# A change to a kernel

A Trainium2 kernel in raw Bass. Each change is traced through the code before it is run; then its result is given, and at the end why.

## The inputs

From the reference program:

~~~python
kernel_name = 'mk_adj_resnorm_d1_adj_r2_33b9d9'
_drawn_inputs = setup_inputs
def setup_inputs(seed: int=0):
    np.random.seed(seed)
    _w = jnp.asarray
    def _rec_inputs():
        import jax
        import jax.numpy as jnp
        _gk = jax.random.key(seed)
        x = -0.0001538 + 1 * jax.random.normal(jax.random.fold_in(_gk, 1), (16, 512, 384), jnp.float32)
        _a = jax.random.bernoulli(jax.random.fold_in(_gk, 2), 0.03125, (16, 512, 512))
        _a = jnp.logical_or(_a, jnp.swapaxes(_a, -1, -2))
        _a = jnp.logical_or(_a, jnp.eye(512, dtype=bool))
        _af = _a.astype(jnp.float32)
        _af = _af * jax.random.uniform(jax.random.fold_in(_gk, 3), (16, 512, 512), jnp.float32, 0.05, 4.42607)
        adj = _af
        return (x, adj)
    x, adj = _rec_inputs()
    def _L0_gnn_setup():
        import jax, jax.numpy as jnp
        import numpy as np
        NUM_HEADS = 12
        HIDDEN = 384
        HEAD = HIDDEN // NUM_HEADS
        SCALE = HIDDEN ** (-0.5)
        key = jax.random.key(seed)
        ks = jax.random.split(key, 8)
        B, N = (16, 256)
        std = HIDDEN ** (-0.5)
        return {'x': jax.random.normal(ks[0], (B, N, HIDDEN), dtype=jnp.float32), 'encoding_bias': jax.random.normal(ks[1], (B, N, N), dtype=jnp.float32), 'Wq': jax.random.normal(ks[2], (HIDDEN, HIDDEN), dtype=jnp.float32) * std, 'Wk': jax.random.normal(ks[3], (HIDDEN, HIDDEN), dtype=jnp.float32) * std, 'Wv': jax.random.normal(ks[4], (HIDDEN, HIDDEN), dtype=jnp.float32) * std, 'bv': jax.random.normal(ks[5], (HIDDEN,), dtype=jnp.float32) * 0.01, 'Wo': jax.random.normal(ks[6], (HIDDEN, HIDDEN), dtype=jnp.float32) * std, 'bo': jax.random.normal(ks[7], (HIDDEN,), dtype=jnp.float32) * 0.01}
    _L0_gnn_all = _L0_gnn_setup()
    _L0_gnn_in = {k: v for k, v in _L0_gnn_all.items() if k in ('Wq', 'Wk', 'Wv', 'bv', 'Wo', 'bo')}
    del _L0_gnn_all
    return {'x': x, 'adj': adj, 'L0_gnn_Wq': _L0_gnn_in['Wq'], 'L0_gnn_Wk': _L0_gnn_in['Wk'], 'L0_gnn_Wv': _L0_gnn_in['Wv'], 'L0_gnn_bv': _L0_gnn_in['bv'], 'L0_gnn_Wo': _L0_gnn_in['Wo'], 'L0_gnn_bo': _L0_gnn_in['bo']}
def setup_inputs(seed=0):
    import zlib
    import numpy as np
    out = dict(_drawn_inputs(seed))
    spreads = {}
    factors = {'L0_gnn_bv': 5.148, 'L0_gnn_bo': 5.682}
    for name, (base, spread) in spreads.items():
        noise = np.random.default_rng([zlib.crc32(name.encode()), seed]).standard_normal(out[name].shape)
        drawn = base * np.exp(spread * noise) if base else spread * noise
        out[name] = jnp.asarray(drawn.astype(out[name].dtype))
    for name, factor in factors.items():
        out[name] = (out[name] * factor).astype(out[name].dtype)
    return out
~~~

## The kernel

This version passes the check below. Parts that the changes do not touch are left out, as marked.

~~~python
from contextlib import ExitStack
import concourse.bass as bass
from concourse import mybir
F32 = mybir.dt.float32
F32R = mybir.dt.float32r
ALU = mybir.AluOpType
ACT = mybir.ActivationFunctionType
AX = mybir.AxisListType
B, N, D = 16, 512, 384
HEADS = 12
HD = D // HEADS
P = 128
SCALE = float(D) ** -0.5
EPS = 1e-5
BIG = 3.0e38
G = D // P
A = P // HD
NT = N // P
HALVES = 2
PER_HALF = NT // HALVES
UNITS = G * HALVES * A * PER_HALF
UNITS_G = UNITS // G
UNITS_H = UNITS_G // HALVES
NHALF = G * HALVES
HN = N // HALVES
BLOCKS = 3
STACK_DMAS = BLOCKS * 2 * A
SLOTS = 3
# ... lines 29 to 47 stand in the diff
    return not (first and rel < 0) and not (last and rel > 0)
def unit(u):
    g, r = divmod(u, UNITS_G)
# ... lines 51 to 71 stand in the diff
        engine.wait_ge(semaphore, count)
def wait_apart(engine, semaphore, count, carried, met):
    count = worked_out(engine, count)
    engine.wait_ge(carried, met)
    engine.wait_ge(semaphore, count)
def worked_out(engine, count):
    return count if isinstance(count, int) else engine.to_reg(count)
def vector_evacs(b, u):
    return b * len(VECTOR_UNITS) + sum(v <= u for v in VECTOR_UNITS) - (
        sum(v > UNITS + u for v in VECTOR_UNITS) if u < 0 else 0)
def scalar_evacs(b, u):
    scalar_units = [v for v in range(UNITS) if v not in VECTOR_UNITS]
    return b * len(scalar_units) + sum(v <= u for v in scalar_units) - (
        sum(v > UNITS + u for v in scalar_units) if u < 0 else 0)
def build(nc, x, adj, wq, wk, wv, bv, wo, bo, out):
    with ExitStack() as ctx:
        def sb(name, shape, dt=F32):
            return ctx.enter_context(nc.sbuf_tensor(name, shape, dt))
        def bank(name):
            return ctx.enter_context(nc.psum_tensor(name, [P, N], F32))
# ... lines 92 to 95 left out
        bv_rows, bo_rows = sb("bv_rows", [P, D]), sb("bo_rows", [P, D])
        w_hi, w_lo = sb("w_hi", [P, 4, G, D], F32R), sb("w_lo", [P, 4, G, D], F32R)
        x_rows = sb("x_rows", [P, NT, D])
        resid = sb("resid", [P, NT, D])
        xt_hi, xt_lo = sb("xt_hi", [P, G, N], F32R), sb("xt_lo", [P, G, N], F32R)
        kt_hi, kt_lo = sb("kt_hi", [P, 2, N], F32R), sb("kt_lo", [P, 2, N], F32R)
        qt_hi, qt_lo = sb("qt_hi", [P, 2, N], F32R), sb("qt_lo", [P, 2, N], F32R)
        k_stack = sb("k_stack", [BLOCKS * HD, G, A, N], F32R)
        q_stack = sb("q_stack", [BLOCKS * HD, G, A, N], F32R)
        adj_rows = sb("adj_rows", [P, NT, N])
        v_rows = sb("v_rows", [P, NT, D])
        neg_a = sb("neg_a", [P, SLOTS, N])
        p_rows = sb("p_rows", [P, SLOTS, N])
        pt = sb("pt", [P, 2, A * NT * HN])
        o_cols = sb("o_cols", [P, N])
        ot_hi, ot_lo = sb("ot_hi", [P, G, N], F32R), sb("ot_lo", [P, G, N], F32R)
        y = sb("y", [P, 2, D])
        neg_max, row_sum = sb("neg_max", [P, UNITS]), sb("row_sum", [P, UNITS])
        k_sum = sb("k_sum", [P, G])
        k_sum_heads = sb("k_sum_heads", [P, P], F32R)
        lin_next, lin = sb("lin_next", [P, UNITS]), sb("lin", [P, UNITS])
        adj_sum = sb("adj_sum", [P, NT])
# ... lines 118 to 120 left out
        recip_heads = sb("recip_heads", [P, UNITS_G, HD])
# ... lines 122 to 125 left out
        o_bank = bank("o_bank")
        chunk_banks = [bank(f"chunk_bank{i}") for i in range(BANKS)]
        w_loaded, bias_loaded, x_loaded, resid_loaded = map(sem, ("w_loaded", "bias_loaded", "x_loaded", "resid_loaded"))
        adj_loaded = [sem(f"adj_loaded{t}") for t in range(NT)]
        stack_loaded = [sem(f"stack_loaded{g}") for g in range(G)]
        stored = [sem(f"stored{i}") for i in range(2)]
        ident_ready, mask_cleared, mask_ready = sem("ident_ready"), sem("mask_cleared"), sem("mask_ready")
        w_turned, w_hi_ready, w_lo_ready = sem("w_turned"), sem("w_hi_ready"), sem("w_lo_ready")
        x_turned, x_hi_ready, x_lo_ready = sem("x_turned"), sem("x_hi_ready"), sem("x_lo_ready")
        kq_done, kq_hi_ready, kq_lo_ready = sem("kq_done"), sem("kq_hi_ready"), sem("kq_lo_ready")
        k_sum_ready, lin_done, lin_read = sem("k_sum_ready"), sem("lin_done"), sem("lin_read")
        v_done, v_ready = sem("v_done"), sem("v_ready")
        scores_done, max_done, exp_done = sem("scores_done"), sem("max_done"), sem("exp_done")
        turned, pt_by_vector, pt_by_scalar = sem("turned"), sem("pt_by_vector"), sem("pt_by_scalar")
        pv_done, adj_summed, lin_moved, stats = sem("pv_done"), sem("adj_summed"), sem("lin_moved"), sem("stats")
        recip_ready, r_done, r_ready = sem("recip_ready"), sem("r_done"), sem("r_ready")
        o_ready, o_hi_ready, o_lo_ready = sem("o_ready"), sem("o_hi_ready"), sem("o_lo_ready")
        norm_scalars = sem("norm_scalars")
        proj_done, norm_step, y_ready, resid_ready = sem("proj_done"), sem("norm_step"), sem("y_ready"), sem("resid_ready")
# ... lines 145 to 154 stand in the diff
                return u, 0
            return (None, 0) if last else (u - UNITS, 1)
        block = ctx.enter_context(nc.Block())
        def bodies(engine, body, last_part):
            body(0, True, False)
            with engine.Fori(1, B - 1) as b:
                body(b, False, False)
            body(B - 1, False, True)
            last_part()
        @block.sync
        def _(sp):
            def load_x(b):
                wait(sp, x_turned, G * b)
                sp.dma_start(x_rows[:, :, :], x[bass.ds(b, 1)].rearrange("o (t p) d -> p (o t) d", p=P)).then_inc(x_loaded, 16)
            def load_adj(b, t):
                sp.dma_start(adj_rows[:, t, :], adj[bass.ds(b, 1), t * P:(t + 1) * P, :].rearrange("o p n -> p (o n)")).then_inc(adj_loaded[t], 16)
            def load_resid(b):
                stores = worked_out(sp, 16 * (NT // 2) * b)
                wait(sp, norm_step, 4 * NT * b)
                for slot in stored:
                    wait(sp, slot, stores)
                sp.dma_start(resid[:, :, :], x[bass.ds(b, 1)].rearrange("o (t p) d -> p (o t) d", p=P)).then_inc(resid_loaded, 16)
            def stack(b, g):
                parts_made = worked_out(sp, 2 * G * b + 2 * g + 2)
                wait(sp, scores_done, UNITS * (b - 1) + UNITS_G * (g + 1))
                sp.wait_ge(kq_lo_ready, parts_made)
                for a in range(A):
                    own = slice(HD * a, HD * a + HD)
                    for to, parts in ((k_stack, (kt_hi, kt_lo, kt_hi)), (q_stack, (qt_hi, qt_hi, qt_lo))):
                        for j, part in enumerate(parts):
                            sp.dma_start(to[HD * j:HD * j + HD, g, a, :].bitcast(F32), part[own, g % 2, :].bitcast(F32)).then_inc(stack_loaded[g], 16)
            def store(b, t):
                sp.wait_ge(y_ready, NT * b + t + 1)
                sp.dma_start(out[bass.ds(b, 1), t * P:(t + 1) * P, :].rearrange("o p d -> p (o d)"), y[:, t % 2, :]).then_inc(stored[t % 2], 16)
            for w, src in enumerate((wq, wk, wv, wo)):
                sp.dma_start(w_rows[:, w, :, :], src.rearrange("(t p) i -> p t i", p=P)).then_inc(w_loaded, 16)
            load_x(0)
            for rows, src in ((bv_rows, bv), (bo_rows, bo)):
                sp.dma_start(rows[:, :], src.rearrange("(o d) -> o d", o=1).broadcast_to([P, D])).then_inc(bias_loaded, 16)
            for t in range(NT):
                load_adj(0, t)
            for g in range(G):
                stack(0, g)
# ... lines 198 to 209 stand in the diff
                        for n2 in range(PER_HALF):
                            load_adj(b + 1, half * PER_HALF + n2)
                    stack(b + 1, 2)
            def last_part():
                for t in range(NT):
                    store(B - 1, t)
                for slot in stored:
                    sp.wait_ge(slot, 16 * NT // 2 * B)
            bodies(sp, body, last_part)
        @block.gpsimd
        def _(pool):
            nc.gpsimd.memset(ident[:, :], 0.0).then_inc(mask_cleared, 1)
            nc.gpsimd.memset(head_mask[:, :], 0.0).then_inc(mask_cleared, 1)
# ... lines 223 to 227 left out
            for a in range(A):
                own = slice(HD * a, HD * a + HD)
                if a:
                    pool.wait_ge(mask_ready, a)
                nc.gpsimd.memset(head_mask[own, own], 1.0).then_inc(mask_ready, 1)
            def add_bias(b):
                pool.wait_ge(resid_loaded, 16 * (b + 1))
                nc.gpsimd.tensor_tensor(resid[:, :, :], resid[:, :, :], bo_rows[:, :].unsqueeze(1).broadcast_to([P, NT, D]),
                                        ALU.add).then_inc(resid_ready, 1)
            def spread(b, g):
                wait(pool, r_done, G * b + g)
                wait_apart(pool, stats, 6 * (G * b + g + 1), bias_loaded, 32)
                nc.gpsimd.tensor_copy(recip_heads[:, :, :], recip_live[:, :].unsqueeze(2).broadcast_to([P, UNITS_G, HD])).then_inc(recip_ready, 1)
            def low_part(b, g):
                pool.wait_ge(o_hi_ready, G * b + g + 1)
                nc.gpsimd.tensor_tensor(ot_lo[:, g, :], o_cols[:, :], ot_hi[:, g, :].bitcast(F32), ALU.subtract).then_inc(o_lo_ready, 1)
            def normalise(b, t):
                slot = t % 2
                wait_apart(pool, norm_step, 4 * (NT * b + t + 1), bias_loaded, 32)
                nc.gpsimd.tensor_scalar(neg_mean[:, slot, :], mv[:, slot, 0:1], -1.0, 0.0, ALU.mult, ALU.add).then_inc(norm_scalars, 1)
                nc.gpsimd.tensor_tensor(rstd[:, slot, :], variance[:, slot, :], minus_half[:, :], ALU.pow).then_inc(norm_scalars, 1)
                wait_apart(pool, norm_scalars, 2 * (NT * b + t + 1), bias_loaded, 32)
                nc.gpsimd.tensor_scalar(y[:, slot, :], y[:, slot, :], neg_mean[:, slot, :], rstd[:, slot, :], ALU.add, ALU.mult).then_inc(y_ready, 1)
            pool.wait_ge(mask_ready, A)
            pool.wait_ge(bias_loaded, 32)
            def body(b, first, last):
# ... lines 254 to 265 stand in the diff
                for t in range(NT):
                    normalise(B - 1, t)
            bodies(pool, body, last_part)
        @block.tensor
        def _(pe):
            def turn_w(i, bank):
                w, t = divmod(i, G)
                for s in range(G):
                    last = pe.transpose(bank[:, s * P:(s + 1) * P], w_rows[:, w, s, t * P:(t + 1) * P], ident[:, :])
                last.then_inc(w_turned, 1)
            def turn_x(b, t, bank):
                pe.wait_ge(x_loaded, 16 * (b + 1))
# ... lines 278 to 295 stand in the diff
                for t in range(NT):
                    rows = slice(t * P, (t + 1) * P)
# ... lines 298 to 308 stand in the diff
                    last = pe.transpose(bank[:, t * P:(t + 1) * P], recip_heads[:, t * A:(t + 1) * A, :].rearrange("p a d -> p (a d)"), ident[:, :])
                last.then_inc(r_done, 1)
            def scores(b, u):
                g, half, a, n2, t = unit(u)
                if u % UNITS_G == 0:
                    pe.wait_ge(stack_loaded[g], 16 * STACK_DMAS * (b + 1))
                wait(pe, max_done, UNITS * b + u - 1)
                pe.matmul(score_bank[u % 2][:, :], q_stack[:, g, a, t * P:(t + 1) * P], k_stack[:, g, a, :],
                          start=True, stop=True).then_inc(scores_done, 1)
            def turn_p(b, u):
                pe.wait_ge(exp_done, UNITS * b + u + 1)
                if (u - 2) % UNITS in VECTOR_UNITS:
                    wait(pe, pt_by_vector, vector_evacs(b, u - 2))
                else:
                    wait(pe, pt_by_scalar, scalar_evacs(b, u - 2))
# ... lines 324 to 357 stand in the diff
                if chunk is not None:
                    kind, index, b = chunk
                    pe.wait_ge(*{
                        "w": (w_lo_ready, index + 1),
                        "x": (x_lo_ready, G * b + index + 1),
                        "k": (kq_lo_ready, 2 * G * b + 2 * index + 1),
                        "q": (kq_lo_ready, 2 * G * b + 2 * index + 2),
                        "lin": (lin_read, G * b + index + 1),
                        "v": (v_ready, NT * b + index + 1),
                        "o": (norm_step, 4 * (NT * b + index) + 1),
                        "r": (r_ready, G * b + index + 1),
# ... lines 369 to 379 stand in the diff
                for s in range(UNITS):
# ... lines 381 to 397 stand in the diff
            def exponential(b, u):
                act.wait_ge(max_done, UNITS * b + u + 1)
# ... lines 400 to 406 stand in the diff
                    nc.scalar.activation(w_hi[:, w, t, :], bank[:, 0:D], ACT.Copy, scale=SCALE if w == 0 else 1.0).then_inc(w_hi_ready, 1)
                if kind == "x":
                    act.wait_ge(x_turned, G * b + index + 1)
                    nc.scalar.activation(xt_hi[:, index, :], bank[:, :], ACT.Copy).then_inc(x_hi_ready, 1)
                if kind in ("k", "q"):
                    act.wait_ge(kq_done, 2 * G * b + 2 * index + 1 + (kind == "q"))
                    if kind == "k":
                        wait(act, stack_loaded[{0: 2, 1: 1, 2: 0}[index]], 16 * STACK_DMAS * (b + (index == 2)))
                        nc.scalar.activation(kt_hi[:, index % 2, :], bank[:, :], ACT.Copy, accum_out=k_sum[:, index:index + 1]).then_inc(kq_hi_ready, 1)
                    else:
                        nc.scalar.activation(qt_hi[:, index % 2, :], bank[:, :], ACT.Copy).then_inc(kq_hi_ready, 1)
                if kind == "r":
                    act.wait_ge(r_done, G * b + index + 1)
                    wait(act, o_lo_ready, G * b + index)
                    nc.scalar.activation(o_cols[:, :], bank[:, :], ACT.Copy).then_inc(r_ready, 1)
            def round_o(b, g):
                act.wait_ge(o_ready, G * b + g + 1)
                if g == 0:
                    wait(act, proj_done, NT * b)
                nc.scalar.activation(ot_hi[:, g, :], o_cols[:, :], ACT.Copy).then_inc(o_hi_ready, 1)
            def take_pt(b, u):
                g, half, a, n2, t = unit(u)
                h = g * HALVES + half
                act.wait_ge(turned, UNITS * b + u + 1)
# ... lines 431 to 438 stand in the diff
                for s in range(UNITS):
                    u, rel = ahead(s, AHEAD, last)
                    if u is not None:
# ... lines 442 to 454 stand in the diff
        def _(dve):
            def row_max(b, u):
                g, half, a, n2, t = unit(u)
                if u in (0, 1, UNITS_H, UNITS_H + 1):
                    dve.wait_ge(adj_loaded[t], 16 * (b + 1))
                wait(dve, exp_done, UNITS * b + u + 1 - SLOTS)
                wait_apart(dve, scores_done, UNITS * b + u + 1, adj_loaded[t], 16)
                nc.vector.tensor_tensor_reduce(neg_a[:, u % SLOTS, :], score_bank[u % 2][:, :], adj_rows[:, t, :], -1.0, BIG,
                                               ALU.add, ALU.min, neg_max[:, u:u + 1]).then_inc(max_done, 1)
            def chunk(b, kind, index, bank):
                if kind == "w":
                    w, t = divmod(index, G)
                    dve.wait_ge(w_hi_ready, index + 1)
                    nc.vector.scalar_tensor_tensor(w_lo[:, w, t, :], bank[:, 0:D], SCALE if w == 0 else 1.0,
                                                   w_hi[:, w, t, :].bitcast(F32), ALU.mult, ALU.subtract).then_inc(w_lo_ready, 1)
                if kind == "x":
                    dve.wait_ge(x_hi_ready, G * b + index + 1)
                    nc.vector.tensor_tensor(xt_lo[:, index, :], bank[:, :], xt_hi[:, index, :].bitcast(F32), ALU.subtract).then_inc(x_lo_ready, 1)
                if kind in ("k", "q"):
# ... lines 474 to 479 stand in the diff
                    dve.wait_ge(lin_done, G * b + index + 1)
                    of_heads = bank[:, :].rearrange("p (h n a d) -> p h a n d", h=HALVES, n=PER_HALF, a=A)[:, :, :, :, 0]
                    nc.vector.tensor_copy(lin_next[:, index * UNITS_G:(index + 1) * UNITS_G].rearrange("p (h a n) -> p h a n", h=HALVES, a=A),
                                          of_heads).then_inc(lin_read, 1)
                if kind == "v":
                    dve.wait_ge(v_done, NT * b + index + 1)
                    nc.vector.tensor_tensor(v_rows[:, index, :], bank[:, 0:D], bv_rows[:, :], ALU.add).then_inc(v_ready, 1)
                if kind == "o":
                    residual_norm(b, index, bank)
            def residual_norm(b, t, bank):
                done = 4 * (NT * b + t)
                slot = t % 2
                dve.wait_ge(proj_done, NT * b + t + 1)
                dve.wait_ge(resid_ready, b + 1)
                if t >= 2:
                    dve.wait_ge(stored[slot], 16 * (NT // 2 * b + t // 2))
                nc.vector.tensor_tensor(y[:, slot, :], bank[:, 0:D], resid[:, t, :], ALU.add).then_inc(norm_step, 1)
                dve.wait_ge(norm_step, done + 1)
                nc.vector.bn_stats(bn[:, slot, :], y[:, slot, :]).then_inc(norm_step, 1)
                wait_apart(dve, norm_step, done + 2, norm_step, 1)
                nc.vector.bn_aggr(mv[:, slot, :], bn[:, slot, :]).then_inc(norm_step, 1)
                dve.wait_ge(norm_step, done + 3)
                nc.vector.tensor_scalar(variance[:, slot, :], mv[:, slot, 1:2], EPS, None, ALU.add).then_inc(norm_step, 1)
            def sum_adj(b, half):
                nc.vector.tensor_reduce(adj_sum[:, half * PER_HALF:(half + 1) * PER_HALF],
                                        adj_rows[:, half * PER_HALF:(half + 1) * PER_HALF, :], AX.X, ALU.add).then_inc(adj_summed, 1)
            def move_lin(b):
                dve.wait_ge(lin_read, G * (b + 1))
                nc.vector.tensor_copy(lin[:, :], lin_next[:, :]).then_inc(lin_moved, 1)
            def reciprocals(b, g):
                cols = slice(g * UNITS_G, (g + 1) * UNITS_G)
                done = 6 * (G * b + g)
                def heads(ap):
                    return ap.rearrange("p (h a n) -> p h a n", h=HALVES, a=A)
                dve.wait_ge(exp_done, UNITS * b + (g + 1) * UNITS_G)
                dve.wait_ge(lin_moved, b + 1)
                dve.wait_ge(adj_summed, HALVES * (b + 1))
                nc.vector.tensor_tensor(heads(a_sum[:, :]), heads(lin[:, cols]),
                                        adj_sum[:, :].rearrange("p (h n) -> p h n", h=HALVES).unsqueeze(2).broadcast_to([P, HALVES, A, PER_HALF]),
# ... lines 519 to 521 left out
                dve.wait_ge(stats, done + 2)
                nc.vector.scalar_tensor_tensor(live[:, :], a_sum[:, :], 0.0, max_zero[:, :], ALU.is_equal, ALU.mult).then_inc(stats, 1)
                dve.wait_ge(stats, done + 4)
                nc.vector.tensor_scalar(live[:, :], live[:, :], -1.0, 1.0, ALU.mult, ALU.add).then_inc(stats, 1)
                dve.wait_ge(stats, done + 5)
                wait(dve, recip_ready, G * b + g)
                nc.vector.tensor_tensor(recip_live[:, :].rearrange("p (h n a) -> p h a n", h=HALVES, a=A), heads(recip[:, :]),
                                        heads(live[:, :]), ALU.mult).then_inc(stats, 1)
            def divide_o(b, g):
                dve.wait_ge(r_ready, G * b + g + 1)
                dve.wait_ge(pv_done, NHALF * b + (g + 1) * HALVES)
                nc.vector.tensor_tensor(o_cols[:, :], o_bank[:, :], o_cols[:, :], ALU.mult).then_inc(o_ready, 1)
            def take_pt(b, u):
                g, half, a, n2, t = unit(u)
                h = g * HALVES + half
                dve.wait_ge(turned, UNITS * b + u + 1)
                wait(dve, pv_done, NHALF * b + h - 1)
                nc.vector.tensor_copy(pt_tile(h)[:, a, :, n2 * P:(n2 + 1) * P],
# ... lines 540 to 547 stand in the diff
                for s in range(UNITS):
                    u, rel = ahead(s, AHEAD, last)
                    if u is not None:
                        row_max(b + rel, u)
                    if s == 0:
                        move_lin(b)
                    if s in ADJ_SUM_STEP:
# ... lines 555 to 572 stand in the diff
    import numpy as np
    import concourse.bacc as bacc
    from concourse.bass_utils import run_bass_kernel_spmd
    nc = bacc.Bacc("TRN2", target_bir_lowering=False, num_devices=1)
    given = {"x": x, "adj": adj, "wq": L0_gnn_Wq, "wk": L0_gnn_Wk, "wv": L0_gnn_Wv, "bv": L0_gnn_bv,
             "wo": L0_gnn_Wo, "bo": L0_gnn_bo}
    arrays = {name: np.ascontiguousarray(a) for name, a in given.items()}
    args = [nc.dram_tensor(name, a.shape, mybir.dt.from_np(a.dtype), kind="ExternalInput").ap() for name, a in arrays.items()]
    shape, dtype = OUTPUT
    out = nc.dram_tensor("out", shape, mybir.dt.from_np(np.dtype(dtype)), kind="ExternalOutput").ap()
    build(nc, *args, out)
    return run_bass_kernel_spmd(nc, [arrays], core_ids=[0]).results[0]["out"]
~~~

## The check

Each version is built for the chip and then run in the instruction-level simulator with its race detector on. The run must end, and the outputs must be finite and agree with the reference within bounds. A version can fail by a data race, a semaphore race, a deadlock, NaN or inf, wrong values, a read of memory that it has not written, or a refusal by the build. The simulator fills memory that was never written with NaN and refuses most reads of bytes that still belong to an earlier tile.

## Change 1, to the kernel above

~~~diff
--- before.py
+++ after.py
@@ -29,19 +29,21 @@
 SCORES_AHEAD = 3
 AHEAD = 2
 CHUNKS = [
-    (3, "r", 2, -1), (3, "v", 0, 0), (4, "v", 1, 0), (5, "v", 2, 0), (6, "v", 3, 0),
-    (8, "o", 0, -1), (10, "o", 1, -1), (11, "o", 2, -1), (12, "o", 3, -1),
-    (13, "x", 0, 1), (14, "x", 1, 1), (15, "x", 2, 1),
-    (18, "k", 0, 1), (19, "r", 0, 0), (20, "q", 0, 1), (22, "lin", 0, 1),
-    (23, "k", 1, 1), (26, "q", 1, 1), (28, "lin", 1, 1),
-    (34, "k", 2, 1), (35, "r", 1, 0), (37, "q", 2, 1), (39, "lin", 2, 1),
+    ((1, 2, 3), "v", 0, 0, 0), ((4,), "r", 2, -1, 2), ((4, 5, 6), "v", 1, 0, 1), ((6, 7, 8), "v", 2, 0, 0), ((8, 9, 10), "v", 3, 0, 1),
+    ((10,), "x", 0, 1, 2), ((11,), "x", 1, 1, 2), ((13,), "x", 2, 1, 2),
+    ((15, 16, 17), "k", 0, 1, 0), ((18, 19, 20), "q", 0, 1, 1), ((20,), "r", 0, 0, 2),
+    ((21, 22, 23), "o", 0, -1, 0), ((23,), "lin", 0, 1, 2), ((24, 25, 26), "o", 1, -1, 1), ((27, 28, 29), "o", 2, -1, 0),
+    ((30, 31, 32), "o", 3, -1, 1), ((33, 34, 35), "k", 1, 1, 0), ((36,), "r", 1, 0, 2), ((36, 37, 38), "q", 1, 1, 1),
+    ((39, 40, 41), "k", 2, 1, 0), ((40,), "lin", 1, 1, 2), ((42, 43, 44), "q", 2, 1, 1), ((46,), "lin", 2, 1, 2),
 ]
 VECTOR_READS_AFTER = 1
 BANKS = 3
-FIRST_CHUNKS = [("w", i) for i in range(4 * G)] + [("x", t) for t in range(G)] + [
-    (kind, g) for g in range(G) for kind in ("k", "q", "lin")]
-LAST_CHUNKS = [("r", 2)] + [("o", t) for t in range(NT)]
-PV_STEP = {8 * h + 9: (h, 0) for h in range(NHALF - 1)} | {1: (NHALF - 1, -1)}
+FIRST_CHUNKS = [(kind, index, i % BANKS) for i, (kind, index) in enumerate(
+    [("w", i) for i in range(4 * G)] + [("x", t) for t in range(G)] + [(kind, g) for g in range(G) for kind in ("k", "q", "lin")])]
+LAST_CHUNKS = [("r", 2, 2)] + [("o", t, t % 2) for t in range(NT)]
+PV_STEP = {(UNITS_H * h + 10 + m) % UNITS: (h, m, -((UNITS_H * h + 10 + m) // UNITS)) for h in range(NHALF) for m in range(NT)}
+ROUND_STEP = [33, 39, 7]
+DIVIDE_STEP = [22, 38, 6]
 ADJ_SUM_STEP = [4, 8]
 VECTOR_UNITS = [u for u in range(UNITS) if u % 3 == 1]
 def present(rel, first, last):
@@ -51,21 +53,17 @@
     half, r = divmod(r, UNITS_H)
     a, n2 = divmod(r, PER_HALF)
     return g, half, a, n2, half * PER_HALF + n2
-def chunk_bank(i):
-    return i % BANKS
-def before_in_bank(i, b, first, last):
-    for j in range(i - 1, -1, -1):
-        if chunk_bank(j) == chunk_bank(i) and present(CHUNKS[j][3], first, last):
-            return CHUNKS[j][1], CHUNKS[j][2], b + CHUNKS[j][3]
+def before_in_bank(bank, upto, b, first, last):
+    for steps, kind, index, rel, own in reversed(CHUNKS[:upto]):
+        if own == bank and present(rel, first, last):
+            return kind, index, b + rel
     if first:
-        return before_in_list(FIRST_CHUNKS, len(FIRST_CHUNKS), i, 0)
-    for j in range(len(CHUNKS) - 1, -1, -1):
-        if chunk_bank(j) == chunk_bank(i):
-            return CHUNKS[j][1], CHUNKS[j][2], b - 1 + CHUNKS[j][3]
-def before_in_list(chunks, upto, i, b):
-    for j in range(upto - 1, -1, -1):
-        if chunk_bank(j) == chunk_bank(i):
-            return *chunks[j], b
+        return before_in_list(FIRST_CHUNKS, len(FIRST_CHUNKS), bank, 0)
+    return [(kind, index, b - 1 + rel) for steps, kind, index, rel, own in CHUNKS if own == bank][-1]
+def before_in_list(chunks, upto, bank, b):
+    for kind, index, own in reversed(chunks[:upto]):
+        if own == bank:
+            return kind, index, b
     return None
 def wait(engine, semaphore, count):
     if not (isinstance(count, int) and count <= 0):
@@ -145,10 +143,10 @@
         def pt_tile(h):
             return pt[:, h % 2, :].rearrange("p (a m n) -> p a m n", a=A, m=NT)
         w_rows = pt[:, :, :].rearrange("p b f -> p (b f)")[:, 0:4 * G * D].rearrange("p (w t i) -> p w t i", w=4, t=G)
-        def body_chunks(step, first, last):
-            for i, (at, kind, index, rel) in enumerate(CHUNKS):
-                if at == step and present(rel, first, last):
-                    yield i, kind, index, rel
+        def done_chunks(step, first, last):
+            for steps, kind, index, rel, bank in CHUNKS:
+                if steps[-1] == step and present(rel, first, last):
+                    yield kind, index, rel, chunk_banks[bank]
         def ahead(step, lead, last):
             u = step + lead
             if u < UNITS:
@@ -198,12 +196,12 @@
             def body(b, first, last):
                 if not last:
                     load_x(b + 1)
+                    stack(b + 1, 0)
                 if not first:
                     for t in range(NT):
                         store(b - 1, t)
                 load_resid(b)
                 if not last:
-                    stack(b + 1, 0)
                     stack(b + 1, 1)
                     for half in range(HALVES):
                         sp.wait_ge(max_done, UNITS * b + UNITS - UNITS_H * (HALVES - 1 - half))
@@ -254,12 +252,14 @@
                 if not first:
                     spread(b - 1, 2)
                     low_part(b - 1, 2)
+                spread(b, 0)
+                if not first:
                     for t in range(NT):
                         normalise(b - 1, t)
+                spread(b, 1)
+                low_part(b, 0)
                 add_bias(b)
-                for g in range(G - 1):
-                    spread(b, g)
-                    low_part(b, g)
+                low_part(b, 1)
             def last_part():
                 spread(B - 1, 2)
                 low_part(B - 1, 2)
@@ -278,18 +278,20 @@
                 for s in range(NT):
                     last = pe.transpose(bank[:, s * P:(s + 1) * P], x_rows[:, s, t * P:(t + 1) * P], ident[:, :])
                 last.then_inc(x_turned, 1)
-            def three_products(dst, pairs, done):
+            def three_products(dst, pairs, done, piece):
                 for n, (lhs, rhs) in enumerate(pairs):
-                    last = pe.matmul(dst, lhs, rhs, start=(n == 0), stop=(n == len(pairs) - 1))
-                last.then_inc(done, 1)
+                    if piece in (None, n * G // len(pairs)):
+                        last = pe.matmul(dst, lhs, rhs, start=(n == 0), stop=(n == len(pairs) - 1))
+                if piece in (None, G - 1):
+                    last.then_inc(done, 1)
             def parts(left, left_cols, right, right_cols):
                 return [(left[i][:, t, left_cols], right[j][:, t, right_cols])
                         for t in range(G) for i, j in ((0, 0), (0, 1), (1, 0))]
             def weight(w):
                 return (w_hi[:, w], w_lo[:, w])
-            def project_kq(b, w, g, bank):
+            def project_kq(b, w, g, bank, piece):
                 pe.wait_ge(x_lo_ready, G * (b + 1))
-                three_products(bank[:, :], parts(weight(w), slice(g * P, (g + 1) * P), (xt_hi, xt_lo), slice(0, N)), kq_done)
+                three_products(bank[:, :], parts(weight(w), slice(g * P, (g + 1) * P), (xt_hi, xt_lo), slice(0, N)), kq_done, piece)
             def linear_sums(b, g, bank):
                 pe.wait_ge(k_sum_ready, G * b + g + 1)
                 pe.wait_ge(kq_lo_ready, 2 * G * b + 2 * g + 2)
@@ -298,11 +300,11 @@
                     for n, part in enumerate((qt_hi, qt_lo)):
                         last = pe.matmul(bank[:, rows], part[:, g % 2, rows], k_sum_heads[:, :], start=(n == 0), stop=(n == 1))
                 last.then_inc(lin_done, 1)
-            def project_v(b, t, bank):
-                three_products(bank[:, 0:D], parts((xt_hi, xt_lo), slice(t * P, (t + 1) * P), weight(2), slice(0, D)), v_done)
-            def project_out(b, t, bank):
+            def project_v(b, t, bank, piece):
+                three_products(bank[:, 0:D], parts((xt_hi, xt_lo), slice(t * P, (t + 1) * P), weight(2), slice(0, D)), v_done, piece)
+            def project_out(b, t, bank, piece):
                 pe.wait_ge(o_lo_ready, G * (b + 1))
-                three_products(bank[:, 0:D], parts((ot_hi, ot_lo), slice(t * P, (t + 1) * P), weight(3), slice(0, D)), proj_done)
+                three_products(bank[:, 0:D], parts((ot_hi, ot_lo), slice(t * P, (t + 1) * P), weight(3), slice(0, D)), proj_done, piece)
             def turn_recip(b, g, bank):
                 pe.wait_ge(recip_ready, G * b + g + 1)
                 for t in range(NT):
@@ -324,34 +326,34 @@
                 for m in range(NT):
                     last = pe.transpose(turn_bank[u % 2][:, m * P:(m + 1) * P], p_rows[:, u % SLOTS, m * P:(m + 1) * P], ident[:, :])
                 last.then_inc(turned, 1)
-            def weigh_v(b, h):
+            def weigh_v(b, h, m):
                 g, half = divmod(h, HALVES)
-                if half == 0:
-                    wait(pe, o_ready, G * b + g)
                 if h == 0:
-                    pe.wait_ge(v_ready, NT * (b + 1))
-                pe.wait_ge(pt_by_vector, vector_evacs(b, UNITS_H * (h + 1) - 1))
-                pe.wait_ge(pt_by_scalar, scalar_evacs(b, UNITS_H * (h + 1) - 1))
-                tile = pt_tile(h)
-                for m in range(NT):
-                    for a in range(A):
-                        head = g * P + a * HD
-                        last = pe.matmul(o_bank[a * HD:(a + 1) * HD, half * HN:(half + 1) * HN], v_rows[:, m, head:head + HD],
-                                         tile[:, a, m, :], start=(m == 0), stop=(m == NT - 1), tile_position=(0, a * HD))
-                last.then_inc(pv_done, 1)
-            def chunk(b, kind, index, bank):
+                    pe.wait_ge(v_ready, NT * b + m + 1)
+                if m == 0:
+                    if half == 0:
+                        wait(pe, o_ready, G * b + g)
+                    pe.wait_ge(pt_by_vector, vector_evacs(b, UNITS_H * (h + 1) - 1))
+                    pe.wait_ge(pt_by_scalar, scalar_evacs(b, UNITS_H * (h + 1) - 1))
+                for a in range(A):
+                    head = g * P + a * HD
+                    last = pe.matmul(o_bank[a * HD:(a + 1) * HD, half * HN:(half + 1) * HN], v_rows[:, m, head:head + HD],
+                                     pt_tile(h)[:, a, m, :], start=(m == 0), stop=(m == NT - 1), tile_position=(0, a * HD))
+                if m == NT - 1:
+                    last.then_inc(pv_done, 1)
+            def chunk(b, kind, index, bank, piece=None):
                 if kind == "w":
                     turn_w(index, bank)
                 if kind == "x":
                     turn_x(b, index, bank)
                 if kind in ("k", "q"):
-                    project_kq(b, int(kind == "k"), index, bank)
+                    project_kq(b, int(kind == "k"), index, bank, piece)
                 if kind == "lin":
                     linear_sums(b, index, bank)
                 if kind == "v":
-                    project_v(b, index, bank)
+                    project_v(b, index, bank, piece)
                 if kind == "o":
-                    project_out(b, index, bank)
+                    project_out(b, index, bank, piece)
                 if kind == "r":
                     turn_recip(b, index, bank)
             def bank_free(chunk):
@@ -369,11 +371,11 @@
                     }[kind])
             pe.wait_ge(ident_ready, 1)
             pe.wait_ge(w_loaded, 64)
-            for i, (kind, index) in enumerate(FIRST_CHUNKS):
-                bank_free(before_in_list(FIRST_CHUNKS, i, i, 0))
+            for i, (kind, index, bank) in enumerate(FIRST_CHUNKS):
+                bank_free(before_in_list(FIRST_CHUNKS, i, bank, 0))
                 if kind == "k" and index == 0:
                     pe.wait_ge(w_lo_ready, 4 * G)
-                chunk(0, kind, index, chunk_banks[chunk_bank(i)])
+                chunk(0, kind, index, chunk_banks[bank])
             for u in range(SCORES_AHEAD):
                 scores(0, u)
             def body(b, first, last):
@@ -381,17 +383,20 @@
                     u, rel = ahead(s, SCORES_AHEAD, last)
                     if u is not None:
                         scores(b + rel, u)
-                    if s in PV_STEP and present(PV_STEP[s][1], first, last):
-                        weigh_v(b + PV_STEP[s][1], PV_STEP[s][0])
+                    if s in PV_STEP and present(PV_STEP[s][2], first, last):
+                        weigh_v(b + PV_STEP[s][2], *PV_STEP[s][0:2])
                     turn_p(b, s)
-                    for i, kind, index, rel in body_chunks(s, first, last):
-                        bank_free(before_in_bank(i, b, first, last))
-                        chunk(b + rel, kind, index, chunk_banks[chunk_bank(i)])
+                    for i, (steps, kind, index, rel, bank) in enumerate(CHUNKS):
+                        if s in steps and present(rel, first, last):
+                            if s == steps[0]:
+                                bank_free(before_in_bank(bank, i, b, first, last))
+                            chunk(b + rel, kind, index, chunk_banks[bank], steps.index(s) if len(steps) > 1 else None)
             def last_part():
-                weigh_v(B - 1, NHALF - 1)
-                for i, (kind, index) in enumerate(LAST_CHUNKS):
-                    bank_free(before_in_list(LAST_CHUNKS, i, i, B - 1) or before_in_bank(len(CHUNKS) + (i - len(CHUNKS)) % BANKS, B - 1, False, True))
-                    chunk(B - 1, kind, index, chunk_banks[chunk_bank(i)])
+                for m in range(NT):
+                    weigh_v(B - 1, NHALF - 1, m)
+                for i, (kind, index, bank) in enumerate(LAST_CHUNKS):
+                    bank_free(before_in_list(LAST_CHUNKS, i, bank, B - 1) or before_in_bank(bank, len(CHUNKS), B - 1, False, True))
+                    chunk(B - 1, kind, index, chunk_banks[bank])
             bodies(pe, body, last_part)
         @block.scalar
         def _(act):
@@ -400,7 +405,7 @@
                 wait(act, turned, UNITS * b + u + 1 - SLOTS)
                 nc.scalar.activation(p_rows[:, u % SLOTS, :], neg_a[:, u % SLOTS, :], ACT.Exp, bias=neg_max[:, u:u + 1],
                                      scale=-1.0, accum_out=row_sum[:, u:u + 1]).then_inc(exp_done, 1)
-            def chunk(b, kind, index, bank, i):
+            def chunk(b, kind, index, bank):
                 if kind == "w":
                     w, t = divmod(index, G)
                     act.wait_ge(w_turned, index + 1)
@@ -431,8 +436,8 @@
                 wait(act, pv_done, NHALF * b + h - 1)
                 nc.scalar.activation(pt_tile(h)[:, a, :, n2 * P:(n2 + 1) * P],
                                      turn_bank[u % 2][:, :].rearrange("p (m n) -> p m n", m=NT), ACT.Copy).then_inc(pt_by_scalar, 1)
-            for i, (kind, index) in enumerate(FIRST_CHUNKS):
-                chunk(0, kind, index, chunk_banks[chunk_bank(i)], i)
+            for kind, index, bank in FIRST_CHUNKS:
+                chunk(0, kind, index, chunk_banks[bank])
             for u in range(AHEAD):
                 exponential(0, u)
             def body(b, first, last):
@@ -442,13 +447,13 @@
                         exponential(b + rel, u)
                     if s not in VECTOR_UNITS:
                         take_pt(b, s)
-                    for i, kind, index, rel in body_chunks(s, first, last):
-                        chunk(b + rel, kind, index, chunk_banks[chunk_bank(i)], i)
-                    for i, kind, index, rel in body_chunks(s - VECTOR_READS_AFTER - 2, first, last):
-                        if kind == "r":
-                            round_o(b + rel, index)
+                    for kind, index, rel, bank in done_chunks(s, first, last):
+                        chunk(b + rel, kind, index, bank)
+                    if s in ROUND_STEP and not (first and s == ROUND_STEP[2]):
+                        g = ROUND_STEP.index(s)
+                        round_o(b - (g == 2), g)
             def last_part():
-                chunk(B - 1, "r", 2, chunk_banks[0], 0)
+                chunk(B - 1, "r", 2, chunk_banks[2])
                 round_o(B - 1, 2)
             bodies(act, body, last_part)
         @block.vector
@@ -474,6 +479,7 @@
                     hi, lo = (kt_hi, kt_lo) if kind == "k" else (qt_hi, qt_lo)
                     dve.wait_ge(kq_hi_ready, 2 * G * b + 2 * index + 1 + (kind == "q"))
                     if kind == "k":
+                        wait(dve, lin_done, G * b + index)
                         nc.vector.tensor_scalar(k_sum_heads[:, :], head_mask[:, :], k_sum[:, index:index + 1], None, ALU.mult).then_inc(k_sum_ready, 1)
                     nc.vector.tensor_tensor(lo[:, index % 2, :], bank[:, :], hi[:, index % 2, :].bitcast(F32), ALU.subtract).then_inc(kq_lo_ready, 1)
                 if kind == "lin":
@@ -540,8 +546,8 @@
                                       turn_bank[u % 2][:, :].rearrange("p (m n) -> p m n", m=NT)).then_inc(pt_by_vector, 1)
             dve.wait_ge(mask_ready, A)
             dve.wait_ge(bias_loaded, 32)
-            for i, (kind, index) in enumerate(FIRST_CHUNKS):
-                chunk(0, kind, index, chunk_banks[chunk_bank(i)])
+            for kind, index, bank in FIRST_CHUNKS:
+                chunk(0, kind, index, chunk_banks[bank])
             for u in range(AHEAD):
                 row_max(0, u)
             def body(b, first, last):
@@ -555,18 +561,18 @@
                         sum_adj(b, ADJ_SUM_STEP.index(s))
                     if s % UNITS_G == UNITS_G - 1:
                         reciprocals(b, s // UNITS_G)
-                    for i, kind, index, rel in body_chunks(s - VECTOR_READS_AFTER, first, last):
-                        chunk(b + rel, kind, index, chunk_banks[chunk_bank(i)])
-                    for i, kind, index, rel in body_chunks(s - VECTOR_READS_AFTER - 1, first, last):
-                        if kind == "r":
-                            divide_o(b + rel, index)
+                    for kind, index, rel, bank in done_chunks(s - VECTOR_READS_AFTER, first, last):
+                        chunk(b + rel, kind, index, bank)
+                    if s in DIVIDE_STEP and not (first and s == DIVIDE_STEP[2]):
+                        g = DIVIDE_STEP.index(s)
+                        divide_o(b - (g == 2), g)
                     if s in VECTOR_UNITS:
                         take_pt(b, s)
             def last_part():
                 divide_o(B - 1, 2)
-                for i, (kind, index) in enumerate(LAST_CHUNKS):
+                for kind, index, bank in LAST_CHUNKS:
                     if kind == "o":
-                        chunk(B - 1, kind, index, chunk_banks[chunk_bank(i)])
+                        chunk(B - 1, kind, index, chunk_banks[bank])
             bodies(dve, body, last_part)
 OUTPUT = ((B, N, D), "float32")
 def kernel(x, adj, L0_gnn_Wq, L0_gnn_Wk, L0_gnn_Wv, L0_gnn_bv, L0_gnn_Wo, L0_gnn_bo):
~~~

### Trace

1. Hunks in order.
- CHUNKS becomes (steps, kind, index, rel, bank). Banks are explicit: 0/1 for three-piece chunks, 2 for small ones. PV_STEP spreads four m pieces; ROUND_STEP and DIVIDE_STEP are new.
- `before_in_bank` and `before_in_list` search by bank.
- `done_chunks` yields at the last piece's step.
- SP: `stack(b+1, 0)` moves ahead of the stores and `load_resid`.
- Pool: `spread(b,0)` and `spread(b,1)` move around `normalise`; `add_bias(b)` follows `low_part(b,0)`.
- PE: piece arguments; `weigh_v` per m; `v_ready` wait per m.
- ACT and DVE: `round_o` and `divide_o` at fixed steps; a `lin_done` wait before `k_sum_heads`.

2. Pieces. `n * G // len(pairs)` with 9 pairs and G=3 is n//3, giving 0,1,2. Start falls in piece 0, stop and increment in piece 2. Between pieces other chunks use bank 2 or the other of 0/1. Overlap in bank 0: v0 1-3, v2 6-8, k0 15-17, o0 21-23, o2 27-29, k1 33-35, k2 39-41. Bank 1: v1 4-6, v3 8-10, q0 18-20, o1 24-26, o3 30-32, q1 36-38, q2 42-44. Disjoint in each bank, so no open group is cleared.

3. Bank reuse. Bank 2 list: r2(4), x0(10), x1(11), x2(13), r0(20), lin0(23), r1(36), lin1(40), lin2(46). `bank_free` waits on the DVE consumer, or on ACT's `r_ready` for r. For first=True, v0 looks at FIRST_CHUNKS: 24 entries (12+3+9), bank i%3; the lin entries land at i=17,20,23, all bank 2, k at bank 0, q at bank 1. v0 waits on k2 `kq_lo_ready` 2·2+1=5; kq_lo is serial on DVE, so this is sound. x0 at first: r2 (rel -1) is absent, previous is lin 2. Good. Does an ACT reader precede the DVE reader? xt_lo waits on x_hi, so yes.

4. PE in-order semaphores per kind: v_done counts v0..v3 in order, kq_done k0,q0,k1,q1,k2,q2, proj_done o0..o3. The order in CHUNKS keeps each. r order in the body: r2 of b-1 at 4, r0 at 20, r1 at 36. `r_done` is 3(b-1)+3 then onward. Good.

5. xt lifetime. v(b) reads xt of b at steps 1-10; x(b+1) overwrites xt_hi at ACT step 10 on, after `x_turned`. The PE issues x0 transpose at step 10. Within step 10 the loop goes through CHUNKS in order: v3 piece 2 (steps 8,9,10) precedes x0. PE completes matmuls in program order, so `x_turned` from x0 implies v3 was complete. The listed tuple order puts v3 before x0. xt safe. The race detector needs happens-before; here it comes through the PE's completion order, which the skill's TensorE page states.

6. Does x chunk for last matter: rel 1 absent. `first` drops rel -1: o and r2. Then k1's previous in bank 0 at first: o2, o0 absent, so k0 with b+1: kq_lo_ready 6(b+1)+1. Good. At last: bank 0 v0, v2, o0, o2; for o0, previous v2. `last_part`: bank 0 o(B-1,0) previous: present with last gives o2 of b-1: norm_step 4(NT(B-2)+2)+1. Good. Bank 2 r2: previous r1 at B-1. Good.

7. PV_STEP: h=0: steps 10..13; h=1: 18..21; h=2: 26..29; h=3: 34..37; h=4: 42..45; h=5: 50..53 -> 2..5 with rel -1. Tuple (h,m,rel). UNITS = 3·2·4·2 = 48, UNITS_G 16, UNITS_H 8. h=0 at step 10 requires units 0..7 evacuated. Both evac engines at their step s=7, fine. `v_ready` for m: v0 done at step 3, v3 at step 10 finishes while h0 m=3 is at step 13; DVE reads v3 at step 11. Fine. The wait at h==0 only; later h follow in PE order.
v_rows overwritten by v(b) at DVE step 4 (v0 finishes on PE step 3), while weigh_v(b-1, h5, m) runs at steps 2..5: m=0 at 2, m=1 at 3, m=2 at 4, m=3 at 5. v0's increment at step 3 (after weigh_v m=1 in that step): v_rows[:,0] is read by m=0, step 2, complete before v0's `v_done`. v1 done at 6, after m=1. v2 at 8, after m=2; v3 at 10. Safe.

8. o_bank. h5 of b-1 finishes at PE step 5; divide_o(b-1,2) at DVE step 6, waits `pv_done` and `r_ready`. weigh_v h0 at step 10 waits `o_ready` 3b. h2 at 26 waits o_ready 3b+1, divide at 22. h4 at 42 waits 3b+2, divide at 38; fine. h1 finishes at PE 21; divide step 22.
Two accumulation groups: half 0 (columns 0-255) and half 1 of one bank, four column quadrants. Half 0 finishes before half 1 starts; half 1's start clears bits, leaving data. Each quadrant per a has its own region. Good.

9. pt slots. take_pt of h waits pv_done ≥ 6b+h-1, i.e. h-2 finished. h=2 units begin at s=16, need h0 finished, PE step 13. h=0 of b+1 at s=0 needs h4 of b, step 45; good. h=1 of b+1 (s=8) needs h5 of b, step 5. Does PE depend? turn_p(u) waits for evac u-2 only; at step 10, h0 waits units 0..7 by both. Fine.

10. r chain. reciprocals(b,0) at DVE s=15, spread on Pool, turn_recip PE step 20, ACT chunk at 20, divide 22, low_part needs `round_o` at ACT 33. ACT kind r waits `o_lo_ready` ≥ 3b+index. r1 at 36 needs o_lo for g0: round step 33, fine. r2 at step 4 of next needs low_part(b,1): round step 39. r0 at 20 needs low_part(b-1,2), round at 7.
Question: divide then round, o_cols overwritten by r1 at 36 after o_lo_ready; covered by that wait. DVE divide reads o_cols after `r_ready`. Good.
round_o g==0 waits proj_done NT·b: projections of b-1 all issued, o3 at PE step 32; round at 33. ot_lo written by Pool after o_hi, so also after. ot_hi g=0 at ACT step 33 fine. For first, NT·0 skipped.

11. Project_out of b-1 at steps 21-32 waits `o_lo_ready` 3b (o chunk's b is b-1: G·b). round at 7, fine.

12. Pool order in body b: spread(b-1,2), low_part(b-1,2), spread(b,0), normalise ×4, spread(b,1), low_part(b,0), add_bias(b), low_part(b,1).
spread(b-1,2): waits r_done 3(b-1)+2 and stats. reciprocals(b-1,2) at DVE s=47. spread(b,0): r_done ≥ 3b, stats at DVE 15. The r0 at PE 20 needs spread(b,0): before normalise, so it does not hang on o at 21. normalise t waits norm_step at DVE steps 24,27,30,33. spread(b,1): reciprocals at DVE 31; `recip_ready` needed by PE 36. normalise(3) needs DVE 33, reached. low_part(b,0) after round at ACT 33; ACT r1 at 36 waits it. ACT reaches 36 without Pool beyond that. add_bias(b) waits resid_loaded, which waits norm_step 4·NT·b (DVE 33) and the stores.
DVE reciprocals at 31 waits recip_ready 3b+1 for g=1: spread(b,0). Good. At 15: recip_ready 3b: spread(b-1,2), done.

13. low_part(b,1) sits behind add_bias(b), thus behind load_resid on SP. SP body b: load_x(b+1) (x_turned 3(b+1)... count G·b with b+1, satisfied by x(b+1)? load_x(b+1) needs x_turned 3(b+1), meaning x chunks through index b, done in body b-1). Then stack(b+1,0): waits scores_done 48b+16 (PE step 13 with lead 3) and kq_lo_ready 6(b+1)+2: q0 at DVE step 21. Then store(b-1,t): y_ready 4(b-1)+t+1, Pool normalise. load_resid: stores count 16·2·b on both. Good: stores are issued earlier. Then stack(b+1,1): kq_lo 6(b+1)+4, q1 at 39.
DVE o chunk t≥2 waits stored[slot] 16(2b'+t/2) : store(b',0), issued by SP after stack(b+1,0), which needs q0 at DVE step 21, before o0's DVE step 24. o2 at DVE 30 needs store(b-1,0), which needs normalise 0. No cycle.
o0 with t<2 in slot: y slot 0 reused from the previous body's t=2 store: guarded by `resid_ready` b'+1, whose load waited for stores. residual uses resid of b-1; resid_ready b means add_bias(b-1) done in body b-1. Good.

14. stack waits versus scores: kq for b+1 writes k_stack[g=0] after scores_done for g of b. PE scores(b+1,0) at step 45 needs stack_loaded[0]; SP issued. stack(b+1,1): scores_done 48b+32. Then load_adj halves: max_done 48b+40 and 48b+48; row_max lead 2, so at DVE 45. stack(b+1,2) after that. Is adj safe against `sum_adj`? adj_summed at 4, 8 on DVE precedes in DVE order the max increments; unaltered.
row_max(b+1,0) at DVE s=46 needs adj_loaded, needs max_done 48b+40; fine.
kt slot: k1 ACT waits stack_loaded[1] ≥ 384·b (b is b+1 here): previous iteration's. k2 overwrites slot 0: stack_loaded[0] at b+1: `b + (index==2)`; the SP issues stack(b+1,0) early. k0 overwrites slot 0: needs stack_loaded[2] of b. Good. STACK_DMAS 24, each 16.

15. lin: lin0 at PE 23 waits k_sum_ready 3(b+1)+1 and kq_lo 6(b+1)+2. It reads qt slot 0 and k_sum_heads. k1 at DVE 36 rewrites k_sum_heads, waits lin_done G·b+1. lin1 at PE 40, during k2 (39-41). DVE k2 at 42 waits lin_done for lin1: PE 40, fine. lin1 needs kq_lo of q1, DVE 39. qt slot 0 rewritten by q2 (ACT 44): needs lin0 read done, lin0 PE 23 before q2's kq_done in PE order; fine. q1 slot 1: previous lin1 of earlier body, precedes. q0 of the next body slot 0: lin2 at 46, precedes. qt DMA reads: q0 rewriting slot 0 on ACT follows k0's wait on stack_loaded[2]. ACT k_sum index column: distinct per index; DVE reading k_sum before overwrite next body: k0 ACT is after kq_done, whose bank_free waited on v_ready after that DVE op.
lin_next: DVE lin read at steps 24, 41, 47; DVE step 47 covers lin2 (46+1). move_lin at s=0 next waits lin_read. Good. reciprocals(b,2) at 47 reads lin, moved only at next s=0, same-engine later. WAR on DVE: move_lin writes lin after; a_sum reader's stats waits precede in program.

16. FIRST_CHUNKS with the new lin_done wait: DVE k1 waits lin_done 1; PE issues lin0 before k1 there. Fine. PE lin0 waits kq_lo 2: q0. Good. k1 in bank 0 i=18: waits previous bank 0, k0. Good.

17. Does DVE step 33 o3 versus PE: q1 in bank 1 at 36 waits norm_step 4·(NT(b-1)+3)+1. b tuple is b-1. Good. k1 at 33 waits o2's norm at DVE 30, which waits stored, needing SP at stores; SP has issued stack(b+1,0), fine. PE 33 → DVE 30: DVE row_max lead needs scores u+2 = 32, PE 29. Good. v1 at PE 4 vs q2 of prior, DVE 45. Good. r2 at PE 4 vs lin2, DVE 47: needs PE 46; row_max at 47 is u=1 next, PE score at 46. Good. x0 at PE 10 waits r_ready from ACT step 4, which waits o_lo of low_part(b-1,1), which on Pool follows add_bias(b-1), waiting resid load after stores of b-2. At body b-1: stores there come after normalise on Pool, before add_bias. No cycle. lin0 at 23 waits r0 r_ready, ACT 20: needs low_part(b-1,2), Pool before spread(b,0). Good.
x1 at PE 11 waits x0's DVE step 11: row_max u=13, score from PE 10. take_pt at 10 of PE 10. DVE 11's chunk needs ACT 10; take_pt(11) on ACT comes later. Good.

18. Last part: DVE LAST_CHUNKS o waits stored; ACT r2 bank 2 and PE bank 2 agree; DVE divide_o before o. SP body last: load_resid(B-1) after stores of B-2, then last stores. Pool last: add_bias present. ACT round_o(B-1,2), with o needing o_lo. o in `last_part` t%2 matches.

19. Semaphore hazards: `stored[slot]` waits: two DMAs t, t+2 on one semaphore. DVE's o2 wait at 16(2b'+1) could be met by mixing only if store t+2 is in flight, but y for t=2 follows it. Stack DMAs count full totals per g. The `v_ready` wait NT·b+m+1 is met by ordered DVE increments. resid load_resid wait and first: b=0, wait counts ≤0 skipped.

20. The new wait at `dve.wait_ge` with count `G*b+index` for b=0,index=0 is skipped through `wait`. For Fori values, `r_done` waits in spread use registers; earlier code used the same helpers. Extra register waits may stress allocation; the printed lines give no limit.

21. Forecast: no fault found. The riskiest change is moving `add_bias(b)` and `low_part(b,1)` behind four `normalise` calls together with the SP reorder; the early `stack(b + 1, 0)` depends only on PE 13 and DVE 21, which closes the suspected cycle. The riskiest memory access is `v_rows` rewritten under a spread `weigh_v`, closed by `last.then_inc(done, 1)` on a matmul issued after the reader. A pass is expected.

Verdict before the run: it passes the check (chance of passing: 77 in 100).

### Result

The version passed the check.

## Why change 1 passed

A near version failed with a data race:

~~~text
RaceCondition: Single-core race (core 0)
WRITE(k_sum_heads) without proper synchronization with prior op READ(k_sum_heads) which is PE instruction #520, but this WRITE is only synchronized with PE instructions through #512.
Prior Instruction I-1390 :  PE Matmult out=[dt.float32@chunk_bank2_set+384:[[512, 128], [1, 128]]] in=[dt.float32r@k_sum_heads_set:[[128, 128], [1, 128]], dt.float32r@qt_lo_set+896:[[1024, 128], [1, 128]]] start_tensor_calc=False stop_tensor_calc=True tile_size=(128, 128) tile_position=(0, 0)  update:S[lin_done]++1
[cut]
~~~

From that version to this one:

~~~diff
--- before.py
+++ after.py
@@ -35,5 +35,5 @@
     ((21, 22, 23), "o", 0, -1, 0), ((23,), "lin", 0, 1, 2), ((24, 25, 26), "o", 1, -1, 1), ((27, 28, 29), "o", 2, -1, 0),
     ((30, 31, 32), "o", 3, -1, 1), ((33, 34, 35), "k", 1, 1, 0), ((36,), "r", 1, 0, 2), ((36, 37, 38), "q", 1, 1, 1),
-    ((39, 40, 41), "k", 2, 1, 0), ((41,), "lin", 1, 1, 2), ((42, 43, 44), "q", 2, 1, 1), ((46,), "lin", 2, 1, 2),
+    ((39, 40, 41), "k", 2, 1, 0), ((40,), "lin", 1, 1, 2), ((42, 43, 44), "q", 2, 1, 1), ((46,), "lin", 2, 1, 2),
 ]
 VECTOR_READS_AFTER = 1
@@ -197,4 +197,5 @@
                 if not last:
                     load_x(b + 1)
+                    stack(b + 1, 0)
                 if not first:
                     for t in range(NT):
@@ -202,5 +203,4 @@
                 load_resid(b)
                 if not last:
-                    stack(b + 1, 0)
                     stack(b + 1, 1)
                     for half in range(HALVES):
@@ -253,10 +253,12 @@
                     spread(b - 1, 2)
                     low_part(b - 1, 2)
+                spread(b, 0)
+                if not first:
                     for t in range(NT):
                         normalise(b - 1, t)
+                spread(b, 1)
+                low_part(b, 0)
                 add_bias(b)
-                for g in range(G - 1):
-                    spread(b, g)
-                    low_part(b, g)
+                low_part(b, 1)
             def last_part():
                 spread(B - 1, 2)
@@ -478,4 +480,5 @@
                     dve.wait_ge(kq_hi_ready, 2 * G * b + 2 * index + 1 + (kind == "q"))
                     if kind == "k":
+                        wait(dve, lin_done, G * b + index)
                         nc.vector.tensor_scalar(k_sum_heads[:, :], head_mask[:, :], k_sum[:, index:index + 1], None, ALU.mult).then_inc(k_sum_ready, 1)
                     nc.vector.tensor_tensor(lo[:, index % 2, :], bank[:, :], hi[:, index % 2, :].bitcast(F32), ALU.subtract).then_inc(kq_lo_ready, 1)
~~~

The near version broke at `k_sum_heads`, a single buffer that DVE rewrites for every "k" chunk and PE reads in every "lin" chunk. In the near version `((41,), "lin", 1, 1, 2)` follows `((39, 40, 41), "k", 2, 1, 0)` in the list. At step 41 PE therefore issues k2's last piece, which increments `kq_done`, before lin 1. DVE's k2 write then follows `kq_done` through ACT's `kq_hi_ready`, and nothing there covers lin 1.

The message shows exactly that. The reader writes `chunk_bank2` from `qt_lo` offset 896 = 512 + 384, which is slot 1 and the last row block, hence lin 1. Its own increment is `lin_done`.

This version closes the gap twice. With `((40,), "lin", 1, 1, 2)`, lin 1 is issued before k2's last piece at step 41; the TensorE page says matmuls complete in program order, so k2's `kq_done` now covers it. In addition, `wait(dve, lin_done, G * b + index)` orders the write directly: for index 2 the count 3(b+1)+2 is reached by lin 1's increment. The original kernel had lin 1 at step 28 and k2 at step 34, so PE order protected it. Which of the two alone would remove the race was not run; the diff's moves on SP and Pool do not touch `k_sum_heads`.

The deciding rule, from the code and the message: a rewrite by another engine must wait on something that implies the last reader's completion.

On a chip. No chip run of this version is shown, and a pass in the simulator leaves that open.

The trace in hindsight. Step 15 decided it: "DVE k2 at 42 waits lin_done for lin1" closes the hazard. It does not say that step 40 also orders lin 1 before k2's `kq_done`.

False: step 13, "(PE step 13 with lead 3)", repeated in step 21 as "PE 13". The count 48b+16 needs unit 15, scored at PE step 12. Also step 21, "moving `add_bias(b)` and `low_part(b,1)` behind four `normalise` calls": both already stood behind them; `spread(b, 0)` moved ahead. The conclusions stand.

Step 21 ranks `v_rows` riskiest, although the near run failed at `k_sum_heads`. The result settles step 20's register doubt for this build. Step 12's stats counts rest partly on left-out lines.

To carry over. When a matmul chunk is split into pieces and other chunks are interleaved, check for each single-buffered operand that the rewriter's wait implies completion of the last reader, particularly a reader issued after the piece that carries the increment.
